# Decoder layer: gated scan, WKV cross-attention, product-key expert retrieval and output norm

A Trainium2 kernel in raw Bass, and a series of changes to it. Each change is traced through the code, then its result is given.

Tokens are handled in groups of two sequences. Each group has a mixer half (gated scan, WKV recurrence with a running maximum, two centred norms, a gated feed-forward network and a top-8 product-key search) and an expert half (gather by one-hot matmul, a tanh weight, spread, output matmul and final norm). Every engine runs the same schedule: `MIX` for the first group, a `Fori` loop over `BODY` in which mixer pieces of group g + 1 interleave with expert pieces of group g, and `EXP` for the last group. Data stay in fixed SBUF buffers and eight PSUM banks, while expert row indices pass through `a_scratch` in DRAM to be broadcast into `oh_row`. Counting semaphores order the engines: each wait in the schedule is a group index times the increments per group plus an offset, some semaphores are primed by one or by sixteen, and `mix_step` and `exp_step` order Vector instructions that depend on each other.

## The inputs

The reference program's inputs, by name, type and shape:

~~~text
x: float32 [8, 128, 256]
ctx_2048: float32 [8, 128, 256]
L0_attn_W: float32 [512, 256]
L0_attn_b: float32 [512]
L0_xattn_time_decay: float32 [256]
L0_xattn_time_first: float32 [256]
L0_ffn_W_up: float32 [1024, 256]
L0_ffn_b_up: float32 [1024]
L0_ffn_W_down: float32 [128, 1024]
L0_ffn_b_down: float32 [128]
L0_ffn_W_q: float32 [1024, 128]
L0_ffn_keys: float32 [8, 45, 2, 64]
L0_ffn_down_embed: float32 [2048, 128]
L0_ffn_up_embed: float32 [2048, 256]
~~~

## The kernel

This version passes the check below.

~~~python
from contextlib import ExitStack
import concourse.bass as bass
from concourse import mybir
F32 = mybir.dt.float32
BF16 = mybir.dt.bfloat16
I32 = mybir.dt.int32
U32 = mybir.dt.uint32
ALU = mybir.AluOpType
ACT = mybir.ActivationFunctionType
AX_X = mybir.AxisListType.X
P = 128
def seq(which, *names):
    out = []
    for n in names:
        out.append((which, n) if isinstance(n, str) else (which, *n))
    return out
def rng(name, a, b):
    return [(name, i) for i in range(a, b)]
MIX = seq("m", "load", "attn", ("mean", 0), ("var", 0), "wkv1", "wkv2", "wkv3", ("mean", 1), ("var", 1),
          *rng("up", 0, 4), "down", "query", ("sim", 0), ("best", 0), ("sim", 1), ("best", 1), "choose", "rows")
def gat(a, b):
    o = []
    for i in range(a, b):
        o += [("gather", i)]
        if i:
            o += [("gather_sum", i - 1)]
    if b == 8:
        o += [("gather_sum", 7)]
    return o
def spr(n):
    return [("rowT", n)] * (n >= 2) + [("wcols", n), ("spread", 2 * n), ("spread", 2 * n + 1)]
def zz():
    o = []
    for n in range(8):
        o += [("z", n)]
        if n % 2:
            o += [("zrest", n // 2)]
    return o
EXP = seq("e", "keep", *zz(), "slots", "col", *rng("row", 0, 4), ("rowT", 0), ("rowT", 1), *gat(0, 8), "weigh",
          *spr(0), *spr(1), *spr(2), *spr(3), ("outp", 0), ("outp", 1), ("finish", 0), ("finish", 1), "store")
BODY = (seq("m", "load") + seq("e", "keep", *zz(), "slots") + seq("m", "attn") + seq("e", "col", ("row", 0), ("row", 1))
        + seq("m", ("mean", 0)) + seq("e", *gat(0, 2), ("row", 2), ("row", 3)) + seq("m", ("var", 0))
        + seq("e", *gat(2, 4)) + seq("m", "wkv1") + seq("e", *gat(4, 8)) + seq("m", "wkv2") + seq("e", "weigh", ("rowT", 0), ("wcols", 0), ("spread", 0), ("spread", 1))
        + seq("m", "wkv3") + seq("e", ("rowT", 1), *spr(1)) + seq("m", ("mean", 1)) + seq("e", ("rowT", 2), ("wcols", 2))
        + seq("m", ("var", 1)) + seq("e", ("spread", 4), ("spread", 5)) + seq("m", *rng("up", 0, 4))
        + seq("e", *spr(3)) + seq("m", "down", "query") + seq("e", ("outp", 0))
        + seq("m", ("sim", 0), ("sim", 1), ("best", 0)) + seq("e", ("outp", 1)) + seq("m", ("best", 1)) + seq("e", ("finish", 0), ("finish", 1), "store")
        + seq("m", "choose", "rows"))
def decoder_kernel(nc, xT_in, ctxT_in, attn_WT, attn_b, time_decay, time_first, W_upT, b_up, W_downT, b_down,
                   W_qT, keys_T, down_embed_T, up_embed, out, a_scratch):
    D, TOK = xT_in.shape
    T = out.shape[1]
    KC = D // P
    PAR = 2
    GT = PAR * T
    GROUPS = TOK // GT
    SEQ = KC * PAR
    CROSS = W_upT.shape[1]
    CC = CROSS // P
    QC = W_qT.shape[1] // P
    HH, DK, PH, NK = keys_T.shape
    HEADS = QC
    HALVES = 2
    K8 = 8
    SLOTS = HEADS * K8
    NB = 16
    NROW = P
    BANKP = 16
    NBANK = T // BANKP
    NQ = 4
    QP = T // NQ
    EPS = 1e-5
    NEG = -1e38
    half_rows = (slice(0, SLOTS), slice(SLOTS, 2 * SLOTS))
    assert 2 * SLOTS == P and PAR * NB * BANKP == 512 and D == 256
    with ExitStack() as ctx:
        def sb(name, shape, dt):
            return ctx.enter_context(nc.sbuf_tensor(name, shape, dt))
        def sem(name):
            return ctx.enter_context(nc.semaphore(name))
        wa = sb("wa", [P, KC, 2 * D], F32)
        ba = sb("ba", [P, 2 * KC], F32)
        ba_half = sb("ba_half", [P, 2 * KC], F32)
        decay = sb("decay", [P, KC], F32)
        first = sb("first", [P, KC], F32)
        w_neg = sb("w_neg", [P, KC], F32)
        wup = sb("wup", [P, KC, CROSS], F32)
        bup = sb("bup", [P, CC], F32)
        bup_half = sb("bup_half", [P, CC], F32)
        wdn = sb("wdn", [P, CC, P], F32)
        bdn = sb("bdn", [P, 1], F32)
        wq = sb("wq", [P, QC * P], F32)
        keys = sb("keys", [P, PH, HH * NK], F32)
        deT = sb("deT", [P, NROW, NB], F32)
        ue = sb("ue", [P, NB, D], F32)
        ident = sb("ident", [P, P], F32)
        mean_w = sb("mean_w", [P, P], F32)
        row_id = sb("row_id", [P, 1], F32)
        iota_a = sb("iota_a", [P, NROW // 2, QP], BF16)
        iota8 = sb("iota8", [P, K8], F32)
        minus_half = sb("minus_half", [P, 1], F32)
        eps = sb("eps", [P, 1], F32)
        start_pat = sb("start_pat", [P, SEQ, T], F32)
        decay_pat = sb("decay_pat", [P, SEQ, T], F32)
        warm = sb("warm", [P, 1], F32)
        xT = sb("xT", [P, KC, GT], F32)
        vT = sb("vT", [P, KC, GT], F32)
        gates = sb("gates", [P, SEQ, T], F32)
        y = sb("y", [P, KC, GT], F32)
        sq = sb("sq", [P, KC, GT], F32)
        x1 = sb("x1", [P, KC, GT], F32)
        W = KC * GT
        aa = sb("aa", [P, W + 1], F32)
        x2 = aa[:, 1:W + 1].rearrange("p (k t) -> p k t", k=KC)
        x2keep = sb("x2keep", [P, KC, GT], F32)
        rstd = sb("rstd", [P, GT], F32)
        scr = sb("scr", [P, 2 * CC * GT], F32)
        tanh_gv = scr[:, 0:2 * W]
        eb = scr[:, 0:2 * W]
        ea = scr[:, 2 * W:4 * W]
        uk = scr[:, 4 * W:5 * W]
        q = scr[:, 5 * W:6 * W]
        kv = scr[:, 6 * W:7 * W]
        num = scr[:, 7 * W:8 * W]
        den = kv
        pt = sq[:, :, :].rearrange("p k t -> p (k t)")
        pmax = sb("pmax", [P, W + 1], F32)
        bb = sb("bb", [P, W + 1], F32)
        h1 = scr[:, 0:CC * GT].rearrange("p (c t) -> p c t", c=CC)
        hz = scr[:, CC * GT:2 * CC * GT].rearrange("p (c t) -> p c t", c=CC)
        qT = hz
        hT = sb("hT", [P, GT], F32)
        NS = PAR * SLOTS
        sval = sb("sval", [P, PAR, HALVES, HEADS, K8], F32)
        sidx = sb("sidx", [P, PAR, HALVES, HEADS, K8], U32)
        sums = scr[:, 0:PAR * HEADS * K8 * K8].rearrange("p (r h e) -> p r h e", r=PAR, h=HEADS)
        pick = qT.rearrange("p c t -> p (c t)")[:, 0:NS * K8].rearrange("p (s i) -> p s i", i=K8)
        sc = sb("sc", [P, PAR, HEADS, K8], F32)
        pk = sb("pk", [P, PAR, HEADS, K8], U32)
        pij = sb("pij", [P, 2, NS], U32)
        ixy = sb("ixy", [P, 2, NS], F32)
        flat = sb("flat", [P, NS], I32)
        ab_i = sb("ab_i", [P, 2, NS], I32)
        abp = sb("abp", [P, 3, NS], F32)
        a16 = sb("a16", [P, NS], BF16)
        esc = sb("esc", [P, PAR * HEADS, K8], F32)
        esum = sb("esum", [P, PAR * HEADS], F32)
        aT = sb("aT", [P, T], BF16)
        aT_hi = sb("aT_hi", [P, T], BF16)
        bT = sb("bT", [P, T], BF16)
        pT = sb("pT", [P, T], F32)
        oh_row = sb("oh_row", [P, T, P], BF16)
        oh_rowT = sb("oh_rowT", [P, 2, NROW, QP], BF16)
        oh_col = sb("oh_col", [P, NB, T], BF16)
        Z = sb("Z", [P, NB, GT], F32)
        Zr = sb("Zr", [P, NB, GT], F32)
        A = Zr[:, :, :].rearrange("p b (r t) -> p r b t", r=PAR)
        zsel = sb("zsel", [P, 2, BANKP, NB], F32)
        zs = sb("zs", [P, T], F32)
        tw = sb("tw", [P, T], F32)
        wr = sb("wr", [P, 2, T], F32)
        w3 = sb("w3", [P, 3, T], BF16)
        wcol = sb("wcol", [P, 2, 3, PAR * NB, QP], BF16)
        stats = sb("stats", [P, PAR, 6], F32)
        mv = sb("mv", [P, PAR, 2], F32)
        vo = sb("vo", [P, PAR], F32)
        spare = sb("spare", [P, 32], F32)
        ob = sb("ob", [P, PAR, D], F32)
        Zh = Z[:, :, :].bitcast(BF16).rearrange("p b (r t e) -> p t r b e", r=PAR, e=2)
        Zrh = Zr[:, :, :].bitcast(BF16).rearrange("p b (r t e) -> p t r b e", r=PAR, e=2)
        Z_hi = Z[:, :, :].bitcast(BF16).rearrange("p b (t e) -> p b t e", e=2)
        Zr_hi = Zr[:, :, :].bitcast(BF16).rearrange("p b (t e) -> p b t e", e=2)
        bank = [ctx.enter_context(nc.psum_tensor(f"bank{i}", [P, 512], F32)) for i in range(8)]
        ps_pair = (bank[1], bank[2])
        ps_out = (bank[0], bank[1])
        ps_ring = (bank[3], bank[4], bank[6], bank[7])
        ps_ln = bank[5]
        s_x = sem("x_loaded")
        s_ctx = sem("ctx_loaded")
        s_w = [sem(f"weights_loaded{i}") for i in range(6)]
        s_const = sem("constants_ready")
        s_cst_pool = sem("pool_constants")
        s_neg = sem("decay_exp")
        s_params = sem("params_ready")
        s_gv = sem("gates_values_ready")
        s_setup = sem("decay_rate_ready")
        s_mix_step = sem("mixer_vector_step")
        s_exp_step = sem("expert_vector_step")
        s_y = sem("ln_input_ready")
        s_mean = sem("mean_ready")
        s_cen = sem("centred_ready")
        s_sq = sem("squares_ready")
        s_var = sem("variance_ready")
        s_ve = sem("variance_eps_ready")
        s_rstd = sem("rstd_ready")
        s_ln = sem("ln_ready")
        s_pmax = sem("running_max_ready")
        s_pt = sem("previous_max_ready")
        s_ebx = sem("update_exponents_ready")
        s_eb = sem("update_factors_ready")
        s_eax = sem("output_exponents_ready")
        s_ea = sem("output_factors_ready")
        s_up = sem("up_ready")
        s_act_h = sem("tanh_h_ready")
        s_h1 = sem("h1_ready")
        s_down = sem("down_ready")
        s_h = sem("h_ready")
        s_q = sem("q_ready")
        s_qT = sem("q_stored")
        s_sim = sem("sim_ready")
        s_simused = sem("sim_used")
        s_top = sem("top_scores_ready")
        s_esc = sem("softmax_exp_ready")
        s_abp = sem("slots_ready")
        s_abpT = sem("slots_transposed")
        s_slotT = sem("slots_stored")
        s_scr = sem("rows_in_dram")
        s_ib = sem("rows_broadcast")
        s_ohr = sem("onehot_row_ready")
        s_ohrT = sem("onehot_rowT_ready")
        s_z = sem("z_ready")
        s_zst = sem("z_stored")
        s_zr = sem("z_rest_ready")
        s_zl = sem("z_low_ready")
        s_keep = sem("x2_kept")
        s_g = sem("gathered_ready")
        s_gused = sem("gathered_used")
        s_gsum = sem("gathered_summed")
        s_m = sem("expert_input_ready")
        s_tw = sem("expert_tanh_ready")
        s_wcol = sem("weighted_cols_ready")
        s_a = sem("token_weights_ready")
        s_ast = sem("token_weights_stored")
        s_out = sem("out_ready")
        s_vo = sem("out_variance_ready")
        s_ro = sem("out_rstd_ready")
        s_ob = sem("out_normed")
        s_store = sem("out_stored")
        BASE, DMA_BASE = 1, 16
        primed = (s_keep, s_y, s_slotT, s_abpT, s_zst, s_g, s_a, s_ast, s_out, s_ob)
        def emit(eng, pieces, restart=None):
            def run(order, mix, exp):
                for which, name, *arg in order:
                    if name in pieces:
                        pieces[name](mix if which == "m" else exp, *arg)
                if restart:
                    restart()
            run(MIX, 0, None)
            with eng.Fori(0, GROUPS - 1) as g:
                run(BODY, g + 1, g)
            run(EXP, None, GROUPS - 1)
        block = ctx.enter_context(nc.Block())
        @block.sync
        def _(sp):
            sp.dma_start(wa[:, :, :], attn_WT.rearrange("(k p) d -> p k d", p=P)).then_inc(s_w[0], 16)
            sp.dma_start(ba[:, :], attn_b).then_inc(s_w[0], 16)
            sp.dma_start(decay[:, :], time_decay).then_inc(s_w[1], 16)
            sp.dma_start(first[:, :], time_first).then_inc(s_w[1], 16)
            sp.dma_start(bup[:, :], b_up).then_inc(s_w[1], 16)
            sp.dma_start(wup[:, :, :], W_upT.rearrange("(k p) d -> p k d", p=P)).then_inc(s_w[2], 16)
            sp.dma_start(wdn[:, :, :], W_downT.rearrange("(k p) d -> p k d", p=P)).then_inc(s_w[3], 16)
            sp.dma_start(bdn[:, :], b_down).then_inc(s_w[3], 16)
            sp.dma_start(wq[:, :], W_qT).then_inc(s_w[4], 16)
            sp.wait_ge(s_cst_pool, 2)
            for hh in range(HH):
                sp.dma_start(keys[hh * DK:(hh + 1) * DK, :, hh * NK:(hh + 1) * NK], keys_T[hh]).then_inc(s_w[4], 16)
            sp.dma_start(deT[:, :, :].rearrange("p a b -> p (a b)"), down_embed_T).then_inc(s_w[5], 16)
            sp.dma_start(ue[:, :, :].rearrange("p b d -> p (b d)"),
                         up_embed.rearrange("(a b) d -> a (b d)", b=NB)).then_inc(s_w[5], 16)
            def rows(g):
                sp.wait_ge(s_abp, g + 1)
                sp.dma_start(a_scratch[bass.ds(g, 1), :, :].rearrange("o t s -> t (o s)"), a16[:, :]).then_inc(s_scr, 16)
                sp.wait_ge(s_g, g * NBANK + BASE)
                sp.wait_ge(s_store, g * 16 + DMA_BASE)
                sp.wait_ge(s_scr, g * 16 + 16)
                sp.dma_start(oh_row[:, :, :].rearrange("p t s -> p (t s)"),
                             a_scratch[bass.ds(g, 1), :, :].rearrange("o t s -> o (t s)").broadcast_to([P, T * P])
                             ).then_inc(s_ib, 16)
            def store(g):
                sp.wait_ge(s_ob, g * PAR + PAR + BASE)
                sp.dma_start(out.rearrange("(g r) t d -> g t r d", r=PAR)[bass.ds(g, 1)].rearrange("o t r d -> (o t) r d"),
                             ob[:, :, :]).then_inc(s_store, 16)
            emit(sp, dict(rows=rows, store=store))
            sp.wait_ge(s_store, 16 * GROUPS + DMA_BASE)
        @block.gpsimd
        def _(pool):
            for s in primed:
                pool.sem_inc(s, BASE)
            pool.sem_inc(s_store, DMA_BASE)
            nc.gpsimd.memset(keys[:, :, :], 0.0).then_inc(s_cst_pool, 1)
            nc.gpsimd.memset(ident[:, :], 0.0).then_inc(s_cst_pool, 1)
            nc.gpsimd.memset(minus_half[:, :], -0.5)
            nc.gpsimd.memset(eps[:, :], EPS)
            nc.gpsimd.memset(mean_w[:, :], 1.0 / D)
            nc.gpsimd.memset(wcol[:, :, :, :, :], 0.0)
            nc.gpsimd.memset(pmax[:, 0:1], 0.0)
            nc.gpsimd.memset(aa[:, 0:1], 0.0)
            nc.gpsimd.memset(bb[:, 0:1], 0.0)
            nc.gpsimd.memset(gates[:, :, 0:1], 0.0)
            nc.gpsimd.memset(start_pat[:, :, :], 0.0).then_inc(s_cst_pool, 1)
            pool.wait_ge(s_cst_pool, 3)
            nc.gpsimd.memset(start_pat[:, :, 0:1], NEG)
            nc.gpsimd.iota(row_id[:, :], [[0, 1]], base=0, channel_multiplier=1, allow_small_or_imprecise_dtypes=True)
            nc.gpsimd.iota(iota8[:, :], [[1, K8]], base=0, channel_multiplier=0, allow_small_or_imprecise_dtypes=True)
            nc.gpsimd.iota(iota_a[:, :, :], [[1, NROW // 2], [0, QP]], base=0, channel_multiplier=0,
                           allow_small_or_imprecise_dtypes=True)
            nc.gpsimd.affine_select(out=ident[:, :], in_=ident[:, :], compare_op=ALU.not_equal, fill=1.0,
                                    base=0, pattern=[[-1, P]], channel_multiplier=1).then_inc(s_const, 1)
            def load(g):
                pool.wait_ge(s_y, g * 2 + BASE)
                cols = bass.ds(g * GT, GT)
                pool.dma_start(xT[:, :, :], xT_in.rearrange("(k p) t -> p k t", p=P)[:, :, cols]).then_inc(s_x, 16)
                pool.dma_start(vT[:, :, :], ctxT_in.rearrange("(k p) t -> p k t", p=P)[:, :, cols]).then_inc(s_ctx, 16)
            def wkv1(g):
                pool.wait_ge(s_pmax, g + 1)
                nc.gpsimd.tensor_tensor(pt[:, :], pmax[:, 0:W], start_pat[:, :, :].rearrange("p s t -> p (s t)"),
                                        ALU.add).then_inc(s_pt, 1)
            def zrest(g, n):
                c = slice(n * NB // NQ, (n + 1) * NB // NQ)
                pool.wait_ge(s_zr, g * NQ + n + 1)
                nc.gpsimd.tensor_tensor(Z_hi[:, c, :, 0], Zr[:, c, :], Zr_hi[:, c, :, 1],
                                        ALU.subtract).then_inc(s_zl, 1)
            def finish(g, r):
                pool.wait_ge(s_vo, g * PAR + r + 1)
                nc.gpsimd.tensor_tensor(vo[:, r:r + 1], vo[:, r:r + 1], minus_half[:, 0:1], ALU.pow).then_inc(s_ro, 1)
            emit(pool, dict(load=load, wkv1=wkv1, zrest=zrest, finish=finish))
        @block.scalar
        def _(act):
            act.wait_ge(s_w[1], 48)
            act.wait_ge(s_w[0], 32)
            nc.scalar.activation(w_neg[:, :], decay[:, :], ACT.Exp)
            nc.scalar.mul(ba_half[:, :], ba[:, :], 0.5)
            nc.scalar.mul(bup_half[:, :], bup[:, :], 0.5).then_inc(s_neg, 1)
            act.wait_ge(s_neg, 1)
            act.wait_ge(s_const, 1)
            act.wait_ge(s_w[3], 32)
            def attn(g):
                act.wait_ge(s_params, g * 2 + 1)
                for k in range(KC):
                    nc.scalar.activation(tanh_gv[:, k * GT:(k + 1) * GT], ps_ring[0][:, k * GT:(k + 1) * GT], ACT.Tanh,
                                         bias=ba_half[:, k:k + 1], scale=0.5)
                act.wait_ge(s_params, g * 2 + 2)
                for k in range(KC):
                    last = nc.scalar.activation(tanh_gv[:, W + k * GT:W + (k + 1) * GT],
                                                ps_ring[1][:, k * GT:(k + 1) * GT], ACT.Tanh,
                                                bias=ba[:, KC + k:KC + k + 1])
                last.then_inc(s_gv, 1)
            def mean(g, n):
                act.wait_ge(s_cen, g * 2 + n + 1)
                nc.scalar.activation(sq[:, :, :], (x1, x2)[n][:, :, :], ACT.Square).then_inc(s_sq, 1)
            def var(g, n):
                act.wait_ge(s_var, g * 2 + n + 1)
                nc.scalar.activation(rstd[:, :], ps_ln[:, GT:2 * GT], ACT.Sqrt, bias=eps[:, 0:1]).then_inc(s_rstd, 1)
            def wkv1(g):
                act.wait_ge(s_ebx, g + 1)
                nc.scalar.activation(eb, eb, ACT.Exp).then_inc(s_eb, 1)
                act.wait_ge(s_eax, g + 1)
                nc.scalar.activation(ea, ea, ACT.Exp).then_inc(s_ea, 1)
            def keep(g):
                act.wait_ge(s_ln, g * 2 + 2)
                act.wait_ge(s_out, g * PAR + BASE)
                nc.scalar.copy(x2keep[:, :, :], x2[:, :, :]).then_inc(s_keep, 1)
            def up(g, j):
                act.wait_ge(s_up, g * (CC // 2) + j + 1)
                for c in (2 * j, 2 * j + 1):
                    ps = ps_ring[j][:, (c % 2) * GT:(c % 2 + 1) * GT]
                    nc.scalar.activation(hz[:, c, :], ps, ACT.Identity, bias=bup_half[:, c:c + 1], scale=0.5)
                    last = nc.scalar.activation(h1[:, c, :], ps, ACT.Tanh, bias=bup_half[:, c:c + 1], scale=0.5)
                last.then_inc(s_act_h, 1)
            def down(g):
                act.wait_ge(s_down, g + 1)
                nc.scalar.activation(hT[:, :], ps_ln[:, 0:GT], ACT.Identity, bias=bdn[:, 0:1]).then_inc(s_h, 1)
            def query(g):
                for j in range(QC // 2):
                    act.wait_ge(s_q, g * (QC // 2) + j + 1)
                    nc.scalar.copy(qT[:, 2 * j:2 * j + 2, :].rearrange("p c t -> p (c t)"),
                                   ps_ring[j][:, :]).then_inc(s_qT, 1)
            def z(g, n):
                act.wait_ge(s_z, g * NBANK + n + 1)
                if n == 0:
                    act.wait_ge(s_g, g * NBANK + BASE)
                nc.scalar.copy(Z[:, 2 * n:2 * n + 2, :].rearrange("p b t -> p (b t)"),
                               ps_ring[n % 4][:, :]).then_inc(s_zst, 1)
            def choose(g):
                act.wait_ge(s_top, g + 1)
                nc.scalar.activation(esc[:, :, :], esc[:, :, :], ACT.Exp).then_inc(s_esc, 1)
            def slots(g):
                act.wait_ge(s_abpT, g + 1 + BASE)
                nc.scalar.copy(aT[:, :], ps_ln[:, 0:T])
                nc.scalar.copy(bT[:, :], ps_ln[:, T:2 * T])
                nc.scalar.copy(pT[:, :], ps_ln[:, 2 * T:3 * T]).then_inc(s_slotT, 1)
            def weigh(g):
                act.wait_ge(s_m, g + 1)
                nc.scalar.activation(tw[:, :], zs[:, :], ACT.Tanh).then_inc(s_tw, 1)
            def spread(g, n):
                act.wait_ge(s_a, g * NBANK + n + 1 + BASE)
                nc.scalar.copy(A[:, :, :, n * BANKP:(n + 1) * BANKP].rearrange("p r b t -> p t r b"),
                               ps_pair[n % 2][:, :].rearrange("p (t r b) -> p t r b", t=BANKP, r=PAR)
                               ).then_inc(s_ast, 1)
            emit(act, dict(attn=attn, mean=mean, var=var, wkv1=wkv1, keep=keep, up=up, down=down, query=query, z=z,
                           choose=choose, slots=slots, weigh=weigh, spread=spread))
        @block.vector
        def _(dve):
            carriers = [0]
            def carry_wait():
                nc.vector.memset(spare[:, carriers[0]:carriers[0] + 1], 0.0)
                carriers[0] += 1
            def stepper(step_sem, per_group):
                count = [0]
                def step(g, ins, before_plain=False):
                    count[0] += 1
                    ins.then_inc(step_sem, 1)
                    dve.wait_ge(step_sem, g * per_group + count[0])
                    if before_plain:
                        carry_wait()
                def restart():
                    assert count[0] in (0, per_group), count[0]
                    count[0] = 0
                return step, restart
            mix_step, mix_restart = stepper(s_mix_step, 27)
            exp_step, exp_restart = stepper(s_exp_step, 10)
            def flat2(t):
                return t[:, :, :].rearrange("p k t -> p (k t)")
            def mean(g, n):
                dve.wait_ge(s_mean, g * 2 + n + 1)
                nc.vector.tensor_tensor((x1, x2)[n][:, :, :], y[:, :, :],
                                        ps_ln[:, 0:GT].unsqueeze(1).broadcast_to([P, KC, GT]),
                                        ALU.subtract).then_inc(s_cen, 1)
            def var(g, n):
                d = (x1, x2)[n]
                dve.wait_ge(s_cen, g * 2 + n + 1)
                dve.wait_ge(s_rstd, g * 2 + n + 1)
                mix_step(g, nc.vector.reciprocal(rstd[:, :], rstd[:, :]))
                nc.vector.tensor_tensor(d[:, :, :], d[:, :, :], rstd[:, :].unsqueeze(1).broadcast_to([P, KC, GT]),
                                        ALU.mult).then_inc(s_ln, 1)
            def attn(g):
                dve.wait_ge(s_gv, g + 1)
                mix_step(g, nc.vector.tensor_scalar(gates[:, :, 1:T],
                                                    tanh_gv[:, 0:W].rearrange("p (s t) -> p s t", t=T)[:, :, 1:T],
                                                    0.5, 0.5, ALU.mult, ALU.add))
                mix_step(g, nc.vector.tensor_tensor_scan(flat2(y), gates[:, :, :].rearrange("p s t -> p (s t)"),
                                                         tanh_gv[:, W:2 * W], 0.0, ALU.mult, ALU.add))
                nc.vector.tensor_tensor(y[:, :, :], y[:, :, :], xT[:, :, :], ALU.add).then_inc(s_y, 1)
            k = flat2(x1)
            def wkv1(g):
                dve.wait_ge(s_ln, g * 2 + 1)
                nc.vector.tensor_tensor_scan(pmax[:, 1:W + 1], decay_pat[:, :, :].rearrange("p s t -> p (s t)"),
                                             k, 0.0, ALU.add, ALU.max).then_inc(s_pmax, 1)
                for c in range(KC):
                    nc.vector.tensor_scalar(uk[:, c * GT:(c + 1) * GT], x1[:, c, :], first[:, c:c + 1], None, ALU.add)
                dve.wait_ge(s_pmax, g + 1)
                nc.vector.tensor_tensor(eb[:, W:2 * W], k, pmax[:, 1:W + 1], ALU.subtract)
                dve.wait_ge(s_pt, g + 1)
                for c in range(KC):
                    last = nc.vector.scalar_tensor_tensor(
                        eb[:, c * GT:(c + 1) * GT], pt[:, c * GT:(c + 1) * GT], w_neg[:, c:c + 1],
                        pmax[:, 1 + c * GT:1 + (c + 1) * GT], ALU.add, ALU.subtract)
                last.then_inc(s_ebx, 1)
                dve.wait_ge(s_ebx, g + 1)
                mix_step(g, nc.vector.tensor_tensor(q, pt[:, :], uk, ALU.max))
                nc.vector.tensor_tensor(ea[:, 0:W], pt[:, :], q, ALU.subtract)
                nc.vector.tensor_tensor(ea[:, W:2 * W], uk, q, ALU.subtract).then_inc(s_eax, 1)
            def wkv2(g):
                dve.wait_ge(s_eb, g + 1)
                dve.wait_ge(s_ctx, g * 16 + 16)
                mix_step(g, nc.vector.tensor_tensor(kv, eb[:, W:2 * W], flat2(vT), ALU.mult))
                dve.wait_ge(s_keep, g + BASE)
                nc.vector.tensor_tensor_scan(aa[:, 1:W + 1], eb[:, 0:W], kv, 0.0, ALU.mult, ALU.add)
                nc.vector.tensor_tensor_scan(bb[:, 1:W + 1], eb[:, 0:W], eb[:, W:2 * W], 0.0, ALU.mult, ALU.add)
            def wkv3(g):
                dve.wait_ge(s_ea, g + 1)
                mix_step(g, nc.vector.tensor_tensor(num, ea[:, W:2 * W], flat2(vT), ALU.mult))
                nc.vector.tensor_tensor(uk, ea[:, 0:W], aa[:, 0:W], ALU.mult)
                mix_step(g, nc.vector.tensor_tensor(den, ea[:, 0:W], bb[:, 0:W], ALU.mult))
                nc.vector.tensor_tensor(num, num, uk, ALU.add)
                mix_step(g, nc.vector.tensor_tensor(den, den, ea[:, W:2 * W], ALU.add))
                mix_step(g, nc.vector.reciprocal(den, den))
                mix_step(g, nc.vector.tensor_tensor(num, num, den, ALU.mult))
                nc.vector.tensor_tensor(flat2(y), num, k, ALU.add).then_inc(s_y, 1)
            def up(g, j):
                dve.wait_ge(s_act_h, g * (CC // 2) + j + 1)
                c = slice(2 * j, 2 * j + 2)
                nc.vector.scalar_tensor_tensor(h1[:, c, :], h1[:, c, :], 1.0, hz[:, c, :],
                                               ALU.add, ALU.mult).then_inc(s_h1, 1)
            def halves_best(g, r):
                dve.wait_ge(s_sim, g * PAR + r + 1)
                carry_wait()
                for hf in range(HALVES):
                    ps = ps_ring[2 * r + hf]
                    for h in range(HEADS):
                        last = nc.vector.max(sval[:, r, hf, h, :], ps[:, h * NK:(h + 1) * NK])
                mix_step(g, last, True)
                for hf in range(HALVES):
                    ps = ps_ring[2 * r + hf]
                    for h in range(HEADS):
                        last = nc.vector.max_index(sidx[:, r, hf, h, :], sval[:, r, hf, h, :],
                                                   ps[:, h * NK:(h + 1) * NK])
                last.then_inc(s_simused, 1)
            def choose(g):
                for r in range(PAR):
                    last = nc.vector.tensor_tensor(
                        sums[:, r].rearrange("p h (i j) -> p h i j", i=K8),
                        sval[:, r, 0].unsqueeze(3).broadcast_to([P, HEADS, K8, K8]),
                        sval[:, r, 1].unsqueeze(2).broadcast_to([P, HEADS, K8, K8]), ALU.add)
                mix_step(g, last, True)
                for r in range(PAR):
                    for h in range(HEADS):
                        last = nc.vector.max(sc[:, r, h, :], sums[:, r, h, :])
                mix_step(g, last)
                sc2 = sc[:, :, :, :].rearrange("p r h k -> p (r h) k")
                nc.vector.tensor_tensor(esc[:, :, :], sc2, sc2[:, :, 0:1].broadcast_to([P, PAR * HEADS, K8]),
                                        ALU.subtract).then_inc(s_top, 1)
                for r in range(PAR):
                    for h in range(HEADS):
                        last = nc.vector.max_index(pk[:, r, h, :], sc[:, r, h, :], sums[:, r, h, :])
                mix_step(g, last)
                pkf = pk[:, :, :, :].rearrange("p r h k -> p (r h k)")
                nc.vector.tensor_scalar(pij[:, 0, :], pkf, 3, None, ALU.logical_shift_right)
                mix_step(g, nc.vector.tensor_scalar(pij[:, 1, :], pkf, K8 - 1, None, ALU.bitwise_and))
                for xy in range(2):
                    mix_step(g, nc.vector.tensor_tensor(pick, pij[:, xy, :].unsqueeze(2).broadcast_to([P, NS, K8]),
                                                    iota8[:, :].unsqueeze(1).broadcast_to([P, NS, K8]), ALU.is_equal))
                    for r in range(PAR):
                        pr = pick[:, r * SLOTS:(r + 1) * SLOTS, :].rearrange("p (h k) i -> p h k i", h=HEADS)
                        last = nc.vector.tensor_tensor(
                            pr, pr, sidx[:, r, xy].unsqueeze(2).broadcast_to([P, HEADS, K8, K8]), ALU.mult)
                    mix_step(g, last)
                    mix_step(g, nc.vector.tensor_reduce(ixy[:, xy, :], pick, AX_X, ALU.add))
                mix_step(g, nc.vector.scalar_tensor_tensor(flat[:, :], ixy[:, 0, :], float(NK), ixy[:, 1, :],
                                                       ALU.mult, ALU.add))
                nc.vector.tensor_scalar(ab_i[:, 0, :], flat[:, :], 4, None, ALU.arith_shift_right)
                mix_step(g, nc.vector.tensor_scalar(ab_i[:, 1, :], flat[:, :], NB - 1, None, ALU.bitwise_and))
                dve.wait_ge(s_abpT, g + BASE)
                nc.vector.tensor_copy(a16[:, :], ab_i[:, 0, :])
                nc.vector.tensor_copy(abp[:, 0:2, :], ab_i[:, :, :])
                dve.wait_ge(s_esc, g + 1)
                mix_step(g, nc.vector.tensor_reduce(esum[:, :], esc[:, :, :], AX_X, ALU.add))
                mix_step(g, nc.vector.reciprocal(esum[:, :], esum[:, :]))
                nc.vector.tensor_tensor(abp[:, 2, :].rearrange("p (s k) -> p s k", k=K8), esc[:, :, :],
                                        esum[:, :].unsqueeze(2).broadcast_to([P, PAR * HEADS, K8]),
                                        ALU.mult).then_inc(s_abp, 1)
            def rowT(g, n):
                dve.wait_ge(s_a, g * NBANK + max(n - 1, 0) * 2 + BASE)
                for hf, src in ((0, aT), (1, aT_hi)):
                    last = nc.vector.tensor_tensor(
                        oh_rowT[:, n % 2, hf * NROW // 2:(hf + 1) * NROW // 2, :],
                        src[:, n * QP:(n + 1) * QP].unsqueeze(1).broadcast_to([P, NROW // 2, QP]),
                        iota_a[:, :, :], ALU.is_equal)
                last.then_inc(s_ohrT, 1)
            def col(g):
                dve.wait_ge(s_slotT, g + 1 + BASE)
                dve.wait_ge(s_a, g * NBANK + BASE)
                nc.vector.tensor_scalar(aT_hi[:, :], aT[:, :], -float(NROW // 2), None, ALU.add)
                for n in range(NQ):
                    last = nc.vector.tensor_tensor(
                        oh_col[:, :, n * QP:(n + 1) * QP],
                        bT[:, n * QP:(n + 1) * QP].unsqueeze(1).broadcast_to([P, NB, QP]),
                        iota_a[:, 0:NB, :], ALU.is_equal)
                exp_step(g, last)
            def zrest(g, n):
                if n == 0:
                    dve.wait_ge(s_out, g * PAR + BASE)
                c = slice(n * NB // NQ, (n + 1) * NB // NQ)
                dve.wait_ge(s_zst, g * NBANK + 2 * n + 2 + BASE)
                nc.vector.tensor_tensor(Zr[:, c, :], Z[:, c, :], Z_hi[:, c, :, 1], ALU.subtract).then_inc(s_zr, 1)
            def row(g, n):
                dve.wait_ge(s_ib, g * 16 + 16)
                o = oh_row[:, n * QP:(n + 1) * QP, :]
                nc.vector.tensor_scalar(o, o, row_id[:, 0:1], None, ALU.is_equal).then_inc(s_ohr, 1)
            def gather(g, n):
                dve.wait_ge(s_g, g * NBANK + n + 1 + BASE)
                if n >= 2:
                    dve.wait_ge(s_gsum, g * NBANK + n - 1)
                ps = ps_pair[n % 2][:, :].rearrange("p (t r b) -> p t r b", t=BANKP, r=PAR)
                for r, rows in enumerate(half_rows):
                    last = nc.vector.tensor_tensor(
                        zsel[rows, n % 2, :, :], ps[rows, :, r, :],
                        oh_col[rows, :, n * BANKP:(n + 1) * BANKP].rearrange("p b t -> p t b"), ALU.mult)
                last.then_inc(s_gused, 1)
            def gather_sum(g, n):
                dve.wait_ge(s_gused, g * NBANK + n + 1)
                nc.vector.tensor_reduce(zs[:, n * BANKP:(n + 1) * BANKP], zsel[:, n % 2, :, :], AX_X,
                                        ALU.add).then_inc(s_gsum, 1)
            def weigh(g):
                dve.wait_ge(s_gsum, g * NBANK + NBANK)
                nc.vector.scalar_tensor_tensor(zs[:, :], zs[:, :], 0.5, pT[:, :], ALU.mult, ALU.mult).then_inc(s_m, 1)
                dve.wait_ge(s_tw, g + 1)
                exp_step(g, nc.vector.scalar_tensor_tensor(wr[:, 0, :], tw[:, :], 1.0, zs[:, :], ALU.add, ALU.mult))
                exp_step(g, nc.vector.tensor_copy(w3[:, 0, :], wr[:, 0, :]))
                exp_step(g, nc.vector.tensor_tensor(wr[:, 1, :], wr[:, 0, :], w3[:, 0, :], ALU.subtract))
                exp_step(g, nc.vector.tensor_copy(w3[:, 1, :], wr[:, 1, :]))
                exp_step(g, nc.vector.tensor_tensor(w3[:, 2, :], wr[:, 1, :], w3[:, 1, :], ALU.subtract))
            def wcols(g, n):
                dve.wait_ge(s_a, g * NBANK + max(n - 1, 0) * 2 + BASE)
                for i in range(3):
                    for r, rows in enumerate(half_rows):
                        last = nc.vector.tensor_tensor(
                            wcol[rows, n % 2, i, r * NB:(r + 1) * NB, :], oh_col[rows, :, n * QP:(n + 1) * QP],
                            w3[rows, i, n * QP:(n + 1) * QP].unsqueeze(1).broadcast_to([SLOTS, NB, QP]),
                            ALU.mult)
                last.then_inc(s_wcol, 1)
            def finish(g, r):
                dve.wait_ge(s_out, g * PAR + r + 1 + BASE)
                ps = ps_out[r][:, 0:D]
                exp_step(g, nc.vector.bn_stats(stats[:, r, :], ps), True)
                exp_step(g, nc.vector.bn_aggr(mv[:, r, :], stats[:, r, :]))
                nc.vector.tensor_scalar(vo[:, r:r + 1], mv[:, r, 1:2], EPS, None, ALU.add).then_inc(s_vo, 1)
                dve.wait_ge(s_ro, g * PAR + r + 1)
                nc.vector.tensor_scalar(ob[:, r, :], ps, mv[:, r, 0:1], vo[:, r:r + 1],
                                        ALU.subtract, ALU.mult).then_inc(s_ob, 1)
            dve.wait_ge(s_const, 1)
            dve.wait_ge(s_neg, 1)
            nc.vector.tensor_scalar(w_neg[:, :], w_neg[:, :], -1.0, None, ALU.mult).then_inc(s_setup, 1)
            dve.wait_ge(s_setup, 1)
            for c in range(KC):
                sl = slice(c * PAR, (c + 1) * PAR)
                nc.vector.tensor_scalar(decay_pat[:, sl, :], start_pat[:, sl, :], w_neg[:, c:c + 1], None, ALU.add)
            def restart():
                mix_restart()
                exp_restart()
            emit(dve, dict(attn=attn, mean=mean, var=var, wkv1=wkv1, wkv2=wkv2, wkv3=wkv3, up=up, best=halves_best,
                           choose=choose, rowT=rowT, col=col, zrest=zrest, row=row, gather=gather,
                           gather_sum=gather_sum, weigh=weigh, wcols=wcols, finish=finish), restart)
        @block.tensor
        def _(pe):
            def mm(out_, lhsT, rhs, start, stop):
                return nc.tensor.matmul(out_, lhsT, rhs, start=start, stop=stop)
            pe.wait_ge(s_const, 1)
            pe.wait_ge(s_w[0], 32)
            pe.wait_ge(s_w[2], 16)
            pe.wait_ge(s_w[3], 32)
            pe.wait_ge(s_w[4], 48)
            pe.wait_ge(s_w[5], 32)
            def attn(g):
                pe.wait_ge(s_x, g * 16 + 16)
                pe.wait_ge(s_zst, g * NBANK + BASE)
                for d in range(2 * KC):
                    for k in range(KC):
                        last = mm(ps_ring[d // KC][:, (d % KC) * GT:(d % KC + 1) * GT],
                                  wa[:, k, d * P:(d + 1) * P], xT[:, k, :], k == 0, k == KC - 1)
                    if d % KC == KC - 1:
                        last.then_inc(s_params, 1)
            def mean(g, n):
                pe.wait_ge(s_slotT, g + BASE)
                pe.wait_ge(s_y, g * 2 + n + 1 + BASE)
                for k in range(KC):
                    last = mm(ps_ln[:, 0:GT], mean_w[:, :], y[:, k, :], k == 0, k == KC - 1)
                last.then_inc(s_mean, 1)
            def var(g, n):
                pe.wait_ge(s_sq, g * 2 + n + 1)
                for k in range(KC):
                    last = mm(ps_ln[:, GT:2 * GT], mean_w[:, :], sq[:, k, :], k == 0, k == KC - 1)
                last.then_inc(s_var, 1)
            def up(g, j):
                pe.wait_ge(s_ln, g * 2 + 2)
                for c in (2 * j, 2 * j + 1):
                    for k in range(KC):
                        last = mm(ps_ring[j][:, (c % 2) * GT:(c % 2 + 1) * GT],
                                  wup[:, k, c * P:(c + 1) * P], x2[:, k, :], k == 0, k == KC - 1)
                last.then_inc(s_up, 1)
            def down(g):
                for c in range(CC):
                    if c % 2 == 0:
                        pe.wait_ge(s_h1, g * (CC // 2) + c // 2 + 1)
                    last = mm(ps_ln[:, 0:GT], wdn[:, c, :], h1[:, c, :], c == 0, c == CC - 1)
                last.then_inc(s_down, 1)
            def query(g):
                pe.wait_ge(s_h, g + 1)
                for c in range(QC):
                    last = mm(ps_ring[c // 2][:, (c % 2) * GT:(c % 2 + 1) * GT],
                              wq[:, c * P:(c + 1) * P], hT[:, :], True, True)
                    if c % 2:
                        last.then_inc(s_q, 1)
            def sim(g, r):
                pe.wait_ge(s_qT, g * (QC // 2) + QC // 2)
                for c in range(QC):
                    hf, hp = c // (QC // 2), c % (QC // 2)
                    last = mm(ps_ring[2 * r + hf][:, hp * HH * NK:(hp + 1) * HH * NK],
                              qT[:, c, r * T:(r + 1) * T], keys[:, c, :], True, True)
                last.then_inc(s_sim, 1)
            def z(g, n):
                if n == 0:
                    pe.wait_ge(s_simused, g * PAR + PAR)
                if n >= 4:
                    pe.wait_ge(s_zst, g * NBANK + n - 3 + BASE)
                for j in range(2):
                    last = mm(ps_ring[n % 4][:, j * GT:(j + 1) * GT], deT[:, :, 2 * n + j], hT[:, :], True, True)
                last.then_inc(s_z, 1)
            def slots(g):
                pe.wait_ge(s_abp, g + 1)
                for i in range(3):
                    last = nc.tensor.transpose(ps_ln[:, i * T:(i + 1) * T], abp[:, i, :], ident[:, :])
                last.then_inc(s_abpT, 1)
            def gather(g, n):
                if n == 0:
                    pe.wait_ge(s_zl, g * NQ + NQ)
                    pe.wait_ge(s_ast, g * NBANK + BASE)
                    pe.wait_ge(s_ob, g * PAR + BASE)
                if n % 2 == 0:
                    pe.wait_ge(s_ohr, g * NQ + n // 2 + 1)
                if n >= 2:
                    pe.wait_ge(s_gused, g * NBANK + n - 1)
                for i in range(BANKP):
                    t = n * BANKP + i
                    o = ps_pair[n % 2][:, i * PAR * NB:(i + 1) * PAR * NB].rearrange("p (r b) -> p r b", r=PAR)
                    mm(o, oh_row[:, t, :], Zh[:, t, :, :, 1], True, False)
                    mm(o, oh_row[:, t, :], Zrh[:, t, :, :, 1], False, False)
                    last = mm(o, oh_row[:, t, :], Zh[:, t, :, :, 0], False, True)
                last.then_inc(s_g, 1)
            def spread(g, n):
                if n == 0:
                    pe.wait_ge(s_gused, g * NBANK + NBANK)
                if n % 2 == 0:
                    pe.wait_ge(s_ohrT, g * NQ + n // 2 + 1)
                    pe.wait_ge(s_wcol, g * NQ + n // 2 + 1)
                if n >= 2:
                    pe.wait_ge(s_ast, g * NBANK + n - 1 + BASE)
                for i in range(BANKP):
                    t = n * BANKP + i
                    for part in range(3):
                        last = mm(ps_pair[n % 2][:, i * PAR * NB:(i + 1) * PAR * NB],
                                  oh_rowT[:, (t // QP) % 2, :, t % QP], wcol[:, (t // QP) % 2, part, :, t % QP],
                                  part == 0, part == 2)
                last.then_inc(s_a, 1)
            def outp(g, r):
                if r == 0:
                    pe.wait_ge(s_ast, g * NBANK + NBANK + BASE)
                    pe.wait_ge(s_keep, g + 1 + BASE)
                    pe.wait_ge(s_ob, g * PAR + BASE)
                for b in range(NB):
                    mm(ps_out[r][:, 0:D], A[:, r, b, :], ue[:, b, :], b == 0, False)
                for k in range(KC):
                    last = mm(ps_out[r][:, k * P:(k + 1) * P], x2keep[:, k, r * T:(r + 1) * T],
                              ident[:, :], False, k == KC - 1)
                last.then_inc(s_out, 1)
            emit(pe, dict(attn=attn, mean=mean, var=var, up=up, down=down, query=query, sim=sim, z=z, slots=slots,
                          gather=gather, spread=spread, outp=outp))
def kernel(x, ctx_2048, L0_attn_W, L0_attn_b, L0_xattn_time_decay, L0_xattn_time_first, L0_ffn_W_up, L0_ffn_b_up,
           L0_ffn_W_down, L0_ffn_b_down, L0_ffn_W_q, L0_ffn_keys, L0_ffn_down_embed, L0_ffn_up_embed):
    import numpy as np
    import concourse.bacc as bacc
    from concourse.bass_utils import run_bass_kernel_spmd
    def lay(a):
        return np.ascontiguousarray(a)
    def cols(a):
        a = np.asarray(a)
        return lay(a.reshape(-1, P).T)
    x, ctx_2048 = np.asarray(x), np.asarray(ctx_2048)
    B, T, D = x.shape
    heads, nk, halves, dk = L0_ffn_keys.shape
    arrays = {
        "xT_in": lay(x.reshape(B * T, D).T),
        "ctxT_in": lay(ctx_2048.reshape(B * T, D).T),
        "attn_WT": lay(np.asarray(L0_attn_W).T),
        "attn_b": cols(L0_attn_b),
        "time_decay": cols(L0_xattn_time_decay),
        "time_first": cols(L0_xattn_time_first),
        "W_upT": lay(np.asarray(L0_ffn_W_up).T),
        "b_up": cols(L0_ffn_b_up),
        "W_downT": lay(np.asarray(L0_ffn_W_down).T),
        "b_down": cols(L0_ffn_b_down),
        "W_qT": lay(np.asarray(L0_ffn_W_q).T),
        "keys_T": lay(np.asarray(L0_ffn_keys).reshape(heads // 2, 2, nk, halves, dk).transpose(1, 4, 3, 0, 2)
                      .reshape(2, dk, halves * heads // 2, nk)),
        "down_embed_T": lay(np.asarray(L0_ffn_down_embed).T),
        "up_embed": lay(np.asarray(L0_ffn_up_embed)),
    }
    nc = bacc.Bacc("TRN2", target_bir_lowering=False, num_devices=1)
    args = [nc.dram_tensor(name, a.shape, mybir.dt.from_np(a.dtype), kind="ExternalInput").ap()
            for name, a in arrays.items()]
    out = nc.dram_tensor("out", (B, T, D), F32, kind="ExternalOutput").ap()
    a_scratch = nc.dram_tensor("a_scratch", (B // 2, T, P), BF16, kind="Internal").ap()
    decoder_kernel(nc, *args, out, a_scratch)
    return run_bass_kernel_spmd(nc, [arrays], core_ids=[0]).results[0]["out"]
~~~

## The check

Each version is built for the chip and then run in the instruction-level simulator with its race detector on. The run must end, and the outputs must be finite and agree with the reference within bounds. A version can fail by a data race (a PSUM bank conflict among them), a semaphore race, a deadlock, NaN or inf, wrong values, a read of memory that it has not written, or a refusal by the build. The simulator fills memory that was never written with NaN and refuses most reads of bytes that still belong to an earlier tile.

## Change 1, to the kernel above

~~~diff
--- before.py
+++ after.py
@@ -569,8 +569,6 @@
                 nc.vector.tensor_scalar(o, o, row_id[:, 0:1], None, ALU.is_equal).then_inc(s_ohr, 1)
             def gather(g, n):
                 dve.wait_ge(s_g, g * NBANK + n + 1 + BASE)
-                if n >= 2:
-                    dve.wait_ge(s_gsum, g * NBANK + n - 1)
                 ps = ps_pair[n % 2][:, :].rearrange("p (t r b) -> p t r b", t=BANKP, r=PAR)
                 for r, rows in enumerate(half_rows):
                     last = nc.vector.tensor_tensor(
~~~

The change removes the Vector engine's wait on `s_gsum` in `gather` for `n >= 2`, so a product may be written into `zsel[:, n % 2]` without that wait. Two things are to be checked: whether `gather_sum` for `n - 2` has finished reading that half of `zsel` before `gather` overwrites it, and whether the remaining `s_gsum` wait in `weigh` covers all eight writes of `zs`.

In `BODY`, `*gat(2, 4)` expands to gather 2, sum 1, gather 3, sum 2. `gather_sum(g, 1)` reads `zsel[:, 1]`, and the next Vector instruction is the first product of `gather(g, 3)`, which writes `zsel[:, 1]`. Its only wait is `dve.wait_ge(s_g, g * NBANK + n + 1 + BASE)`. The Tensor engine raises that count after `pe.wait_ge(s_gused, g * NBANK + n - 1)`, at n = 3 the group's second `s_gused`, given by `gather(g, 1)`, ahead of the reduce. The latest Vector step waited on is the reciprocal in `var`, also ahead of it. No wait covers the reduce's read, so the write is unordered against it.

By the model in the Trainium skill ("VectorE: DVE Perf Modes") a chip holds this product until the reduce has finished, because its PSUM input starts in quadrant 0 and the previous PSUM read started in quadrant 2. Under that model only the detector's rule is broken.

`weigh` waits for `g * NBANK + NBANK`, and eight sums each raise `s_gsum` once, so `zs` is covered. The race on `zsel` decides.

Verdict: it fails with a data race.

Result: the version failed with a data race.

~~~text
RaceCondition: Single-core race (core 0)
WRITE(zsel) without proper synchronization with prior op READ(zsel) which is DVE instruction #185, but this WRITE is only synchronized with DVE instructions through #181.
Prior Instruction I-774 : DVE TensorReduce wait:S[gathered_used]>=R[DVE_tmp_747] out=[dt.float32@zs_set+16:[[128, 128], [1, 16]]] in=[dt.float32@zsel_set+256:[[512, 128], [16, 16], [1, 16]]] op=AluOpType.add axis=AxisListType.X  update:S[gathered_summed]++1
Current Instruction I-776 : DVE TensorTensor wait:S[gathered_ready]>=R[DVE_tmp_691] out=[dt.float32@zsel_set+256:[[512, 64], [1, 256]]] in=[dt.float32@bank2_set:[[512, 64], [32, 16], [1, 16]], dt.bfloat16@oh_col_set+48:[[2048, 64], [1, 16], [128, 16]]] op=AluOpType.mult 
~~~

## Change 2, to the kernel above

~~~diff
--- before.py
+++ after.py
@@ -592,15 +592,16 @@
                 exp_step(g, nc.vector.tensor_tensor(w3[:, 2, :], wr[:, 1, :], w3[:, 1, :], ALU.subtract))
             def wcols(g, n):
                 dve.wait_ge(s_a, g * NBANK + max(n - 1, 0) * 2 + BASE)
-                for i in range(3):
-                    for r, rows in enumerate(half_rows):
-                        last = nc.vector.tensor_tensor(
-                            wcol[rows, n % 2, i, r * NB:(r + 1) * NB, :], oh_col[rows, :, n * QP:(n + 1) * QP],
-                            w3[rows, i, n * QP:(n + 1) * QP].unsqueeze(1).broadcast_to([SLOTS, NB, QP]),
-                            ALU.mult)
+                c = slice(n * QP, (n + 1) * QP)
+                for r, rows in enumerate(half_rows):
+                    last = nc.vector.tensor_tensor(
+                        wcol[rows, n % 2, :, r * NB:(r + 1) * NB, :],
+                        oh_col[rows, :, c].unsqueeze(1).broadcast_to([SLOTS, 3, NB, QP]),
+                        w3[rows, :, c].unsqueeze(2).broadcast_to([SLOTS, 3, NB, QP]), ALU.mult)
                 last.then_inc(s_wcol, 1)
             def finish(g, r):
                 dve.wait_ge(s_out, g * PAR + r + 1 + BASE)
+                dve.wait_ge(s_store, g * 16 + DMA_BASE)
                 ps = ps_out[r][:, 0:D]
                 exp_step(g, nc.vector.bn_stats(stats[:, r, :], ps), True)
                 exp_step(g, nc.vector.bn_aggr(mv[:, r, :], stats[:, r, :]))
~~~

The change folds the three multiplies per row half in `wcols` into one broadcast multiply, and makes `finish` wait on `s_store`. Two things are to be checked: whether the four-dimensional views of `wcol`, `oh_col` and `w3` are legal operands that pair the same elements as the loop over `i`, and whether the `s_store` count that `finish` awaits is reached by stores of earlier groups alone.

`wcol` is `[P, 2, 3, PAR * NB, QP]`, so the output view is 64 partitions by 3, 16 and 32 elements with steps 1024, 32 and 1. `oh_col[rows, :, c]` gains a zero step over the 3 parts, and `w3[rows, :, c]` a zero step over the 16 columns. Each operand has its partitions in dim 0 and three free dims, the rank of the `sums` add in `choose`, and only inputs repeat elements. Element (i, b, t) is `oh_col` at (b, t) times `w3` at (i, t), the pairing of the loop over `i`. The second multiply still raises `s_wcol` once per call.

`finish` awaits `g * 16 + DMA_BASE`. The semaphore starts at 16 through `pool.sem_inc(s_store, DMA_BASE)`, and each store adds 16, so the stores of groups 0 to g - 1 reach the count; group 0 needs only the priming. `store(g - 1)` waits for `s_ob` at 2g + 1, raised by `finish(g - 1, 1)`, which precedes `finish(g, 0)` on the Vector engine. No wait depends on itself.

Verdict: it passes the check.

Result: the version passed the check.

## Change 3, to the kernel above

~~~diff
--- before.py
+++ after.py
@@ -196,6 +196,8 @@
         s_ln = sem("ln_ready")
         s_pmax = sem("running_max_ready")
         s_pt = sem("previous_max_ready")
+        s_tanh = sem("gate_tanh_ready")
+        s_uk = sem("first_key_ready")
         s_ebx = sem("update_exponents_ready")
         s_eb = sem("update_factors_ready")
         s_eax = sem("output_exponents_ready")
@@ -271,7 +273,6 @@
                 sp.wait_ge(s_abp, g + 1)
                 sp.dma_start(a_scratch[bass.ds(g, 1), :, :].rearrange("o t s -> t (o s)"), a16[:, :]).then_inc(s_scr, 16)
                 sp.wait_ge(s_g, g * NBANK + BASE)
-                sp.wait_ge(s_store, g * 16 + DMA_BASE)
                 sp.wait_ge(s_scr, g * 16 + 16)
                 sp.dma_start(oh_row[:, :, :].rearrange("p t s -> p (t s)"),
                              a_scratch[bass.ds(g, 1), :, :].rearrange("o t s -> o (t s)").broadcast_to([P, T * P])
~~~

The change declares two semaphores, `s_tanh` and `s_uk`, that nothing uses, and removes the wait on `s_store` from `rows`. Two things are to be checked: whether the previous group's `store` has finished reading `ob` before `finish` writes it again, and whether successive `store` transfers that increment `s_store` remain ordered well enough for its final wait to be sound.

On the SP queue `store(g - 1)`, which reads 128 partitions of `ob`, is issued before both transfers of `rows(g)`. The second of those fills 128 partitions of `oh_row` and raises `s_ib`. By the Trainium skill ("DMA: Bandwidth & Descriptors"), slowest dims of 128 spread a transfer over all 16 engines, and within one queue of one engine a completed later descriptor means that an earlier one has finished reading. `row` waits with `dve.wait_ge(s_ib, g * 16 + 16)`, which needs all 16 engines. `finish(g, r)` stands behind `row(g, 0)` on the Vector engine, so the reads of `ob` are over.

The same page makes each completion increment a write that lands after every earlier write from its engine. The 16 increments of `s_ib` therefore land after the 16 that `store(g - 1)` gives `s_store`. `store(g)` waits for `s_ob` from `finish(g, 1)`, so two stores never overlap. The final wait, `16 * GROUPS + DMA_BASE`, equals the priming plus every store's 16. The unused semaphores make 68 declared of the 256 on the core, of which some are reserved.

Verdict: it passes the check.

Result: the version passed the check.
